# A change to a kernel

A Trainium2 kernel in raw Bass. Each change is traced through the code before it is run; then its result is given, and at the end why.

## The inputs

From the reference program:

~~~python
kernel_name = 'mk_gnn_resnorm_d2_gnn_r8_616a2f'
~~~

The reference program's inputs, by name, type and shape:

~~~text
x: float32 [12500, 16]
src: int32 [400000]
dst: int32 [400000]
edge_attr_3: float32 [400000, 3]
edge_attr_48: float32 [400000, 48]
L0_gnn_fc0_w1: float32 [48, 48]
L0_gnn_fc0_b1: float32 [48]
L0_gnn_fc0_w2: float32 [48, 320]
L0_gnn_fc0_b2: float32 [320]
L0_gnn_fc1_w1: float32 [48, 48]
L0_gnn_fc1_b1: float32 [48]
L0_gnn_fc1_w2: float32 [48, 320]
L0_gnn_fc1_b2: float32 [320]
L0_gnn_bn0_gs: float32 [16]
L0_gnn_bn0_bs: float32 [16]
L0_gnn_bn0_gv: float32 [4]
L0_gnn_bn1_gs: float32 [16]
L0_gnn_bn1_bs: float32 [16]
L1_gnn_W1: float32 [16, 64]
L1_gnn_b1: float32 [64]
L1_gnn_W2: float32 [64, 64]
L1_gnn_b2: float32 [64]
L1_gnn_W3: float32 [64, 16]
L1_gnn_b3: float32 [16]
~~~

## The kernel

This version passes the check below. Parts that the changes do not touch are left out, as marked.

~~~python
from contextlib import ExitStack
import concourse.bass as bass
from concourse import mybir
F32 = mybir.dt.float32
I32 = mybir.dt.int32
ALU = mybir.AluOpType
ACT = mybir.ActivationFunctionType
AX = mybir.AxisListType
N = 12500
E = 400000
P = 128
T = 5
R = 5
GE = P * T
NG = E // GE
ROUNDS = NG // R
W = 32
NP, NA = 125, 100
NS, NV, NC = 16, 4, 3
FE = 48
WN = NS * NS + NS * NV
FT = NS + NV * NC
# ... lines 23 to 28 stand in the diff
EPS = 1e-5
def at_least(eng, sem, value):
    if not isinstance(value, int) or value > 0:
        eng.wait_ge(sem, value)
def exists(g):
    return not isinstance(g, int) or 0 <= g < NG
# ... lines 35 to 42 left out
def group(s, j, off=0):
    return s * R + (j + off), (j + off) % R, s + ((j + off) // R + 1)
# ... lines 45 to 49 left out
    def sb(self, name, shape, dt=F32):
        return self.stack.enter_context(self.nc.sbuf_tensor(f"{self.stage}_{name}", shape, dt))
    def banks(self):
        return [self.stack.enter_context(self.nc.psum_tensor(f"{self.stage}_bank{i}", [P, 512], F32)) for i in range(8)]
    def sem(self, name):
        self.sems.append(self.nc.alloc_semaphore(f"{self.stage}_{name}"))
        return self.sems[-1]
# ... lines 57 to 61 left out
def linker(eng, sem):
    count = [0]
    def link(ins):
        count[0] += 1
        ins.then_inc(sem, 1)
        eng.wait_ge(sem, count[0])
    return link
def prepare(nc, d, k):
    with Scope(nc, "prep") as c:
# ... lines 71 to 80 left out
        low = c.sb("low", [NP, R])
# ... lines 82 to 89 left out
        loads, made, cleared, tables_zero = (c.sem(x) for x in ("loads", "made", "cleared", "tables_zero"))
# ... lines 91 to 94 left out
        w1_cleared = c.sem("w1_cleared")
        GP = NG // NP
        assert GP == R
        with nc.Block() as block:
            @block.sync
# ... lines 100 to 106 stand in the diff
                for acc, f in zip(d["acc"], ACC_F):
                    for table in acc:
                        sp.dma_start(table.rearrange("(p a) f -> p (a f)", p=P), zeros[:, 0:ACC_ROWS // P * f]).then_inc(tables_zero, 16)
                sp.wait_ge(bases, 1)
                sp.dma_start(d["base_f"].rearrange("o (q j) -> (o q) j", q=NP), basef[:, :]).then_inc(bases_out, 16)
                sp.dma_start(d["base_i"].rearrange("o (q j) -> (o q) j", q=NP), basei[:, :]).then_inc(bases_out, 16)
                sp.wait_ge(bases_out, 32)
                sp.dma_start(k["base"][:, :], d["base_f"].partition_broadcast(P).rearrange("q o g -> q (o g)")).then_inc(bases_in, 16)
                sp.dma_start(k["base_i"][:, :], d["base_i"]).then_inc(bases_in, 16)
                sp.wait_ge(units, 1)
                sp.dma_start(d["units"].rearrange("g p c -> (g p c)").rearrange("(q e) -> q e", q=NP), sq[:, :]).then_inc(units_out, 16)
                sp.wait_ge(bases_in, 32)
                sp.wait_ge(consts, 16 * len(k["loads"]))
                sp.wait_ge(tables_zero, 16 * sum(len(a) for a in d["acc"]))
# ... lines 121 to 128 stand in the diff
                nc.gpsimd.iota(pidx[:, :], [[0, 1]], base=0, channel_multiplier=1).then_inc(made, 1)
# ... lines 130 to 140 stand in the diff
                v.wait_ge(loads, 16)
                dst_g = dst_nat[:, :].rearrange("q (j e) -> q j e", j=R)
                link(nc.vector.tensor_copy(first[:, :], dst_g[:, :, 0]))
                link(nc.vector.tensor_scalar(basef[:, :], first[:, :], float(N - W), None, ALU.min))
                link(nc.vector.tensor_copy(basei[:, :], basef[:, :]))
                v.sem_inc(bases, 1)
# ... lines 147 to 152 left out
                nc.vector.tensor_reduce(bad[:, :], over[:, :], AX.X, ALU.add).then_inc(bad_ready, 1)
                v.wait_ge(ev_in, 16)
                link(nc.vector.tensor_tensor(sq[:, :], ev[:, :], ev[:, :], ALU.mult))
                nc.vector.tensor_reduce(norm[:, :], sq[:, :].rearrange("q (e c) -> q e c", c=NC), AX.X, ALU.add).then_inc(squares, 1)
                v.wait_ge(norms, 1)
                link(nc.vector.tensor_scalar(rnorm[:, :], rnorm[:, :], 1e-12, None, ALU.add))
# ... lines 159 to 171 stand in the diff
                link(nc.vector.tensor_scalar(k["flag"][:, :], ps[0][0:1, 0:1], 1.0, None, ALU.min))
            @block.scalar
            def _(act):
                act.wait_ge(squares, 1)
                nc.scalar.activation(rnorm[:, :], norm[:, :], ACT.Sqrt).then_inc(norms, 1)
# ... lines 177 to 183 stand in the diff
    table = d["between"] if second else d["x"]
# ... lines 185 to 197 stand in the diff
        dst_q = c.sb("dst_q", [P, R, 2 * P], I32)
# ... lines 199 to 223 stand in the diff
        x_ready = c.sem("x_ready")
        rows_in = [c.sem(f"rows_in{i}") for i in range(R)]
        w_made = c.sem("w_made")
        w_used = c.sem("w_used")
        sums = c.sem("sums")
        dots = c.sem("dots")
        x_full = c.sem("x_full")
# ... lines 231 to 239 stand in the diff
        tot_ready = c.sem("tot_ready")
        landed = [c.sem(f"landed{t}") for t in range(T)]
        landings = c.sem("landings")
        refills = c.sem("refills")
        asked = c.sem("asked")
        with nc.Block() as block:
            @block.sync
            def _(sp):
                def step(s, j):
                    g, slot, turn = group(s, j)
                    if windowed:
                        base = sp.value_load(k["base_i"][0:1, bass.ds(g, 1)], min_val=0, max_val=N - W)
                    if not windowed:
                        at_least(sp, w_used, (g - R + 1) * T)
                    at_least(sp, h_made, g - R + 1)
                    at_least(sp, same_ready, g - R + 1)
                    at_least(sp, idx_ready, g - R + 1)
                    at_least(sp, msg_ready, g - R + 1)
                    if windowed:
# ... lines 259 to 265 stand in the diff
                        sp.dma_start(dst_q[0:W, slot, P:2 * P], d["dst_rows"][one, 4:5, :].rearrange("o t e -> (o t) e")
                                     .to_broadcast([W, P])).then_inc(loaded[slot], 16)
                        sp.dma_start(win[:, slot, :], table[bass.ds(base, W), :]
                                     .unsqueeze(0).to_broadcast([4, W, row])).then_inc(loaded[slot], 16)
                    else:
                        sp.dma_start(dst_col[:, slot, :], d["dst_cols"][one].rearrange("o p t -> (o p) t")).then_inc(loaded[slot], 16)
                    sp.dma_start(src_row[:, slot, :], d["src_rows"][one].rearrange("o t e -> o (t e)")
# ... lines 273 to 285 stand in the diff
                        return
                    pool.wait_ge(loaded[slot], 16 * nloads * turn)
                    at_least(pool, w_used, (g - R + 1) * T)
                    pool.sem_inc(asked, 1)
# ... lines 290 to 293 left out
                def step(s, j):
                    g, slot, turn = group(s, j)
                    if not windowed:
                        gather(s, j, 1)
                    pool.wait_ge(tot_ready, g + 1)
                    pool.wait_ge(idx_ready, g + 1)
                    for t in range(T):
                        if not isinstance(g, int) or g > 0:
# ... lines 302 to 308 stand in the diff
                for t in range(T):
                    pool.wait_ge(landed[t], 16 * NG)
            @block.tensor
            def _(pe):
                def front(s, j, off):
                    g, slot, turn = group(s, j, off)
                    if not exists(g):
# ... lines 316 to 327 stand in the diff
                                         start=True, stop=True)
                        nc.tensor.matmul(mix_ps[:, 4 * row:5 * row], hot_t[:, slot, P:2 * P], win[:, slot, :],
                                         start=True, stop=True).then_inc(x_made, 1)
                def weights(s, j):
                    g, slot, turn = group(s, j)
# ... lines 333 to 339 stand in the diff
                    if not exists(g):
                        return
                    pe.wait_ge(same_ready, g + 1)
                    pe.wait_ge(msg_ready, g + 1)
                    at_least(pe, tot_ready, g)
                    if windowed:
                        ahead = g + 3
                        if isinstance(g, int):
# ... lines 348 to 357 stand in the diff
                    weights(s, j)
                    sum_same(s, j, -1)
                over_groups(pe, step)
                sum_same(ROUNDS - 1, R - 1, 0)
            @block.scalar
            def _(act):
                def front(s, j, off):
                    g, slot, turn = group(s, j, off)
                    if not exists(g):
# ... lines 367 to 381 stand in the diff
                    at_least(act, same_ready, g)
                    for t in range(T):
                        ins = nc.scalar.activation(apart[:, t * P:(t + 1) * P], src_row[:, slot, t * P:(t + 1) * P], ACT.Abs,
                                                   bias=src_col[:, slot, t:t + 1], scale=-1.0)
# ... lines 386 to 392 stand in the diff
                    if not exists(g):
# ... lines 394 to 422 stand in the diff
                    else:
                        v.wait_ge(rows_in[slot], 16 * T * turn)
                def dot(s, j, off):
                    g, slot, turn = group(s, j, off)
                    if not second or not exists(g):
                        return
                    if not windowed:
                        v.wait_ge(loaded[slot], 16 * nloads * turn)
                    rows_wait(g, slot, turn)
                    at_least(v, x_full, g)
                    nc.vector.tensor_tensor(vdot[:, :, :, :], xrow[:, slot, :, NS:FT].rearrange("p t (i c) -> p t i c", c=NC),
                                            unit[:, slot, :, :].unsqueeze(2).to_broadcast([P, T, NV, NC]), ALU.mult).then_inc(dots, 1)
                    v.wait_ge(dots, g + 1)
                    nc.vector.tensor_reduce(xrow[:, slot, :, NS:NS + NV], vdot[:, :, :, :], AX.X, ALU.add).then_inc(x_full, 1)
                def step(s, j):
                    g, slot, turn = group(s, j)
                    if second:
# ... lines 440 to 487 stand in the diff
    with Scope(nc, f"sum{stage}{'w' if windowed else 'g'}") as c:
        src_col = c.sb("src_col", [P, R, T], I32)
        dst_col = c.sb("dst_col", [P, R, T], I32)
        rel = c.sb("rel", [P, R, T])
        rows = c.sb("rows_got", [P, R, T, f])
        hot = c.sb("hot", [P, R if windowed else 1, T, nodes])
        bank = c.banks()
# ... lines 495 to 501 left out
        hot_ready = c.sem("hot_ready")
        made = c.sem("made")
# ... lines 504 to 506 left out
        with nc.Block() as block:
            @block.sync
            def _(sp):
                def step(s, j):
                    g, slot, turn = group(s, j)
                    one = bass.ds(g, 1)
                    at_least(sp, made if windowed else emptied, g - R + 1)
                    sp.sem_inc(refills, 1)
                    if table is not None:
                        sp.dma_start(src_col[:, slot, :], d["src_cols"][one].rearrange("o p t -> (o p) t")).then_inc(src_in[slot], 16)
                over_groups(sp, step)
            @block.scalar
            def _(act):
                def step(s, j):
                    g, slot, turn = group(s, j)
                    at_least(act, hot_ready if windowed else emptied, g - R + 1)
                    act.sem_inc(dst_asked, 1)
                    act.dma_start(dst_col[:, slot, :], d["dst_cols"][bass.ds(g, 1)].rearrange("o p t -> (o p) t")).then_inc(dst_in[slot], 16)
                over_groups(act, step)
            if table is not None:
                @block.gpsimd
                def _(pool):
                    def step(s, j):
                        g, slot, turn = group(s, j)
                        pool.wait_ge(src_in[slot], 16 * turn)
                        at_least(pool, made if windowed else emptied, g - R + 1)
                        pool.sem_inc(asked, 1)
# ... lines 534 to 538 left out
            else:
                @block.gpsimd
                def _(pool):
                    pool.sem_inc(asked, 1)
            def sum_tiles(out, slot, hot_slot):
                for t in range(T):
                    left = k["ones"][:, 0:f] if table is None else rows[:, slot, t, :]
                    mm = nc.tensor.matmul(out, left, hot[:, hot_slot, t, :], start=(t == 0), stop=(t == T - 1))
                return mm
            if windowed:
                @block.tensor
                def _(pe):
                    def step(s, j):
                        g, slot, turn = group(s, j)
                        pe.wait_ge(hot_ready, g + 1)
                        if table is not None:
                            pe.wait_ge(got[slot], 16 * T * turn)
                        at_least(pe, added, g - R + 1)
                        sum_tiles(bank[slot][0:f, 0:W], slot, slot).then_inc(made, 1)
# ... lines 558 to 560 left out
                    def one_hot(s, j, off):
                        g, slot, turn = group(s, j, off)
                        if not exists(g):
                            return
                        v.wait_ge(dst_in[slot], 16 * turn)
                        nc.vector.tensor_scalar(rel[:, slot, :], dst_col[:, slot, :], k["base"][:, bass.ds(g, 1)], None,
                                                ALU.subtract).then_inc(rel_ready, 1)
                        v.wait_ge(rel_ready, g + 1)
                        at_least(v, made, g - R + 1)
                        nc.vector.tensor_tensor(hot[:, slot, :, :], k["iota_w"][:, :].unsqueeze(1).to_broadcast([P, T, W]),
                                                rel[:, slot, :].unsqueeze(2).to_broadcast([P, T, W]), ALU.is_equal).then_inc(hot_ready, 1)
# ... lines 572 to 646 left out
                nc.tensor.matmul(ps[0][0:NP, 0:NS], k["ones"][0:NP, 0:NP], part[:, 0:NS], start=True, stop=True).then_inc(sums_total, 1)
                pe.wait_ge(squares_ready, 1)
                nc.tensor.matmul(ps[1][0:NP, 0:NS + NV], k["ones"][0:NP, 0:NP], part[:, :], start=True, stop=True).then_inc(squares_total, 1)
# ... lines 650 to 709 left out
            mm = nc.tensor.matmul(ps[i % 2][0:f, q * NP:(q + 1) * NP], rows[:, 4 * i + q, :], k["ident"][0:NP, 0:NP], start=True, stop=True)
# ... lines 711 to 726 left out
        deg = c.sb("deg", [NP, NA])
        part = c.sb("part", [NP, NS])
        mean = c.sb("mean", [NP, NS])
        rows = c.sb("rows_out", [NP, NA, NS])
        ps = c.banks()
        tab_in = [c.sem(f"tab_in{t}") for t in range(T)]
        dve, x_in, deg_out, deg_in, sums_ready, sums_total, root_asked, root_ready, rows_ready, rows_stored, made, copied = (
            c.sem(x) for x in ("dve", "x_in", "deg_out", "deg_in", "sums_ready", "sums_total", "root_asked", "root_ready",
                               "rows_ready", "rows_stored", "made", "copied"))
# ... lines 736 to 750 left out
                    nc.tensor.matmul(ps[2 + i][0:NP, 0:NS], k["ones"][0:NP, 0:NP], part[:, :], start=True, stop=True).then_inc(sums_total, 1)
# ... lines 752 to 805 left out
def gcn_nodes(nc, d, k, layer):
    fin = (NS, HID)[layer]
    fout = (HID, NS)[layer]
    wts, bias = k["W"][layer], k["b"][layer]
    TB = 4
    NB = NA // TB
    with Scope(nc, f"gcn{layer}") as c:
# ... lines 813 to 815 left out
        rows = c.sb("rows_out", [NP, NA, NS]) if layer else hid
        ps = c.banks()
        z_made, z_used, turned, turned_out, third_made, third_used, dve, rows_ready, rows_stored, made, copied = (
            c.sem(x) for x in ("z_made", "z_used", "turned", "turned_out", "third_made", "third_used", "dve",
                               "rows_ready", "rows_stored", "made", "copied"))
        hid_ready = c.sem("hid_ready")
        with nc.Block() as block:
# ... lines 823 to 833 left out
                        mm = nc.tensor.matmul(ps[2 + i % 2][0:HID, q * NP:(q + 1) * NP], hid[:, i * TB + q, :], k["ident"][0:NP, 0:NP], start=True, stop=True)
# ... lines 835 to 838 left out
                        mm = nc.tensor.matmul(ps[4 + i % 2][0:NP, q * NS:(q + 1) * NS], hidT[:, i % 2, q * NP:(q + 1) * NP], k["W"][2][:, :], start=True, stop=True)
# ... lines 840 to 843 left out
                        mm = nc.tensor.matmul(ps[i % 2][0:NP, q * HID:(q + 1) * HID], by_node(k["aggT"], fin, i * TB + q), wts[:, :], start=True, stop=True)
# ... lines 845 to 859 left out
            def _(v):
                link = linker(v, dve)
                def table_rows(i):
                    v.wait_ge(third_made, i + 1)
                    tiles = slice(i * TB, (i + 1) * TB)
                    nc.vector.tensor_tensor(rows[:, tiles, :], ps[4 + i % 2][0:NP, 0:TB * NS].rearrange("p (a f) -> p a f", a=TB),
                                            k["dis"][:, tiles].unsqueeze(2).to_broadcast([NP, TB, NS]), ALU.mult).then_inc(rows_ready, 1)
                for i in range(NB):
# ... lines 868 to 871 left out
                    ins = nc.vector.tensor_tensor(tmp[:, b, :, :], ps[b][0:NP, 0:TB * HID].rearrange("p (a f) -> p a f", a=TB), dis, ALU.mult)
                    ins.then_inc(z_used, 1)
                    v.wait_ge(z_used, i + 1)
                    link(nc.vector.tensor_tensor(tmp[:, b, :, :], tmp[:, b, :, :], bias[:, :].unsqueeze(1).to_broadcast([NP, TB, HID]), ALU.add))
                    if layer == 0:
                        nc.vector.scalar_tensor_tensor(hid[:, tiles, :], tmp[:, b, :, :], 0.0, dis, ALU.max, ALU.mult).then_inc(rows_ready, 1)
# ... lines 878 to 884 left out
def last_norm(nc, d, k, out):
    TB = 25
    with Scope(nc, "last") as c:
# ... lines 888 to 892 left out
        made, dve, root_asked, root_ready, y_ready, stored = (c.sem(x) for x in ("made", "dve", "root_asked", "root_ready", "y_ready", "stored"))
        with nc.Block() as block:
            @block.tensor
            def _(pe):
                for i in range(NA // TB):
                    for q in range(TB):
                        mm = nc.tensor.matmul(ps[i][0:NP, q * NS:(q + 1) * NS], by_node(k["aggT"], NS, i * TB + q), k["ident"][0:NS, 0:NS],
                                              start=True, stop=True)
                    mm.then_inc(made, 1)
# ... lines 902 to 906 left out
            def _(v):
                link = linker(v, dve)
                for i in range(NA // TB):
                    v.wait_ge(made, i + 1)
                    tiles = slice(i * TB, (i + 1) * TB)
                    ins = nc.vector.tensor_tensor(y[:, tiles, :], ps[i][0:NP, 0:TB * NS].rearrange("p (a f) -> p a f", a=TB),
# ... lines 913 to 916 left out
                def root():
                    v.sem_inc(root_asked, 1)
                    v.wait_ge(root_ready, 1)
                layer_norm(nc, v, link, sq, y, sq, stat, stat2, root)
                v.sem_inc(y_ready, 1)
# ... lines 922 to 926 left out
def build(nc, a, out):
    with ExitStack() as top:
        def sb(name, shape, dt=F32):
            return top.enter_context(nc.sbuf_tensor(name, shape, dt))
        def dram(name, shape, dt=F32):
            return nc.dram_tensor(name, shape, dt, kind="Internal").ap()
        d = {x: a[x] for x in ("x", "src_cols", "src_rows", "dst_cols", "dst_rows", "ev_cols", "ea_t")}
        d["acc"] = [[dram(f"acc{p}_{t}", (ACC_ROWS, ACC_F[p])) for t in range(T)] for p in range(2)]
        d["units"] = dram("units", (NG, P, T * NC))
        d["base_f"] = dram("base_f", (1, NG))
        d["base_i"] = dram("base_int", (1, NG), I32)
# ... lines 938 to 958 stand in the diff
        def either(program):
            flag = nc.values_load(k["flag"][0:1, 0:1], min_val=0, max_val=1)
            with nc.If(flag < 1):
                program(True)
            with nc.Else():
                program(False)
# ... lines 965 to 971 stand in the diff
                zeroed = c.sem("zeroed")
                with nc.Block() as block:
                    @block.vector
# ... lines 975 to 981 stand in the diff
            either(lambda windowed: sum_pass(nc, d, k, 1, d["gcn"][1], HID, windowed))
            gcn_nodes(nc, d, k, 1)
            either(lambda windowed: sum_pass(nc, d, k, 2, d["gcn"][2], NS, windowed))
            last_norm(nc, d, k, out)
_WEIGHTS = ["L0_gnn_fc0_w1", "L0_gnn_fc0_b1", "L0_gnn_fc1_w1", "L0_gnn_fc1_b1", "L0_gnn_bn0_gs", "L0_gnn_bn0_bs", "L0_gnn_bn0_gv",
            "L0_gnn_bn1_gs", "L0_gnn_bn1_bs", "L1_gnn_W1", "L1_gnn_b1", "L1_gnn_W2", "L1_gnn_b2", "L1_gnn_W3", "L1_gnn_b3"]
def lay_out(inputs):
    import numpy as np
    arrays = {name: np.ascontiguousarray(inputs[name]) for name in ["x", *_WEIGHTS]}
# ... lines 991 to 996 left out
    for i in range(2):
        w = np.concatenate([np.asarray(inputs[f"L0_gnn_fc{i}_w2"]), np.asarray(inputs[f"L0_gnn_fc{i}_b2"])[None]])
        if i == 0:
            scalars = w[:, :NS * NS].reshape(FE + 1, NS, NS).transpose(0, 2, 1)
            vectors = w[:, NS * NS:].reshape(FE + 1, NS, NV).transpose(0, 2, 1)
            w = np.concatenate([vectors, scalars], axis=1)
# ... lines 1003 to 1008 stand in the diff
    from concourse.bass_utils import run_bass_kernel_spmd
    nc = bacc.Bacc("TRN2", target_bir_lowering=False, num_devices=1)
    arrays = lay_out(inputs)
    a = {name: nc.dram_tensor(f"in_{name}", v.shape, mybir.dt.from_np(v.dtype), kind="ExternalInput").ap() for name, v in arrays.items()}
    out = nc.dram_tensor("out_nodes", (N, NS), F32, kind="ExternalOutput").ap()
# ... lines 1014 to 1016 left out
~~~

## The check

Each version is built for the chip and then run in the instruction-level simulator with its race detector on. The run must end, and the outputs must be finite and agree with the reference within bounds. A version can fail by a data race, a semaphore race, a deadlock, NaN or inf, wrong values, a read of memory that it has not written, or a refusal by the build. The simulator fills memory that was never written with NaN and refuses most reads of bytes that still belong to an earlier tile.

## Change 1, to the kernel above

~~~diff
--- before.py
+++ after.py
@@ -23,6 +23,9 @@
 ACC_ROWS = 99 * P
 ACC_F = (32, 16)
 HID = 64
+UP, LOW = 3, 64
+BITS = 22
+NB = -(-P // BITS)
 CH = 512
 NCH = -(-N // CH)
 AGG_COLS = NCH * CH
@@ -100,7 +103,7 @@
             def _(sp):
                 sp.dma_start(dst_nat[:, :], d["dst_cols"].rearrange("g p t -> (g p t)").rearrange("(q e) -> q e", q=NP)).then_inc(loads, 16)
                 sp.dma_start(ev[:, :], d["ev_cols"].rearrange("g p c -> (g p c)").rearrange("(q e) -> q e", q=NP)).then_inc(ev_in, 16)
-                sp.wait_ge(w1_cleared, 2)
+                sp.wait_ge(w1_cleared, 4)
                 for to, of in k["loads"]:
                     sp.dma_start(to, of).then_inc(consts, 16)
                 sp.wait_ge(cleared, 1)
@@ -121,8 +124,9 @@
                 sp.wait_ge(units_out, 16)
             @block.gpsimd
             def _(pool):
-                for w1 in k["w1"]:
+                for w1, b1 in zip(k["w1"], k["b1"]):
                     nc.gpsimd.memset(w1[:, :], 0.0).then_inc(w1_cleared, 1)
+                    nc.gpsimd.memset(b1[:, :], 1.0).then_inc(w1_cleared, 1)
                 nc.gpsimd.memset(zeros[:, :], 0.0).then_inc(cleared, 1)
                 nc.gpsimd.memset(k["ones"][:, :], 1.0).then_inc(made, 1)
                 nc.gpsimd.memset(k["ident"][:, :], 0.0).then_inc(made, 1)
@@ -130,11 +134,9 @@
                 nc.gpsimd.iota(iota_w[:, :], [[1, W]], base=0, channel_multiplier=0).then_inc(made, 1)
                 nc.gpsimd.iota(iota_c[:, :], [[1, CH]], base=0, channel_multiplier=0).then_inc(made, 1)
                 pool.wait_ge(made, 5)
-                nc.gpsimd.affine_select(out=k["earlier"][:, :], in_=k["ones"][:, :], compare_op=ALU.is_gt, fill=0.0,
-                                        base=0, pattern=[[-1, P]], channel_multiplier=1).then_inc(made, 1)
                 nc.gpsimd.affine_select(out=k["ident"][:, :], in_=k["ident"][:, :], compare_op=ALU.not_equal, fill=1.0,
                                         base=0, pattern=[[-1, P]], channel_multiplier=1).then_inc(made, 1)
-                pool.wait_ge(made, 7)
+                pool.wait_ge(made, 6)
             @block.vector
             def _(v):
                 link = linker(v, dve)
@@ -159,13 +161,14 @@
                 link(nc.vector.reciprocal(norm[:, :], rnorm[:, :]))
                 nc.vector.tensor_tensor(sq[:, :].rearrange("q (e c) -> q e c", c=NC), ev[:, :].rearrange("q (e c) -> q e c", c=NC),
                                         norm[:, :].unsqueeze(2).to_broadcast([NP, E // NP, NC]), ALU.mult).then_inc(units, 1)
-                v.wait_ge(made, 7)
+                v.wait_ge(made, 6)
                 nc.vector.tensor_copy(k["iota_w"][:, :], iota_w[:, :])
                 nc.vector.tensor_copy(k["iota_c"][:, :], iota_c[:, :])
                 link(nc.vector.tensor_scalar(k["spare"][:, :], pidx[:, :], float(N), None, ALU.add))
                 link(nc.vector.tensor_scalar(pmod[:, :], pidx[:, :], W - 1, None, ALU.bitwise_and))
                 link(nc.vector.tensor_copy(pmodf[:, :], pmod[:, :]))
                 nc.vector.tensor_reduce(k["quad"][:, :], k["ident"][:, :].rearrange("p (q i) -> p q i", q=4), AX.X, ALU.add)
+                nc.vector.tensor_reduce(k["fold"][:, :], k["ident"][:, :].rearrange("p (q i) -> p i q", q=4), AX.X, ALU.add)
                 v.wait_ge(bases_in, 32)
                 link(nc.vector.tensor_scalar(k["base_p"][:, :], k["base"][:, :], pmodf[:, 0:1], None, ALU.add))
                 v.wait_ge(bad_sum, 1)
@@ -177,7 +180,7 @@
             @block.tensor
             def _(pe):
                 pe.wait_ge(bad_ready, 1)
-                pe.wait_ge(made, 7)
+                pe.wait_ge(made, 6)
                 nc.tensor.matmul(ps[0][0:NP, 0:1], k["ones"][0:NP, 0:NP], bad[:, :], start=True, stop=True).then_inc(bad_sum, 1)
 def message_pass(nc, d, k, second, windowed):
     nin, nout = (NS + NV, NS) if second else (NS, NV + NS)
@@ -185,13 +188,16 @@
     row = FT if second else NS
     acc = d["acc"][second]
     accw = ACC_F[second]
-    sent = NS if second else FT + 1
     at = 0 if second else NV
-    msgw = NS if second else NV + FT + 1
+    ones_at = nout + NV * NC
+    bits_at = at + accw
+    full = accw if second else accw + NB
+    msgw = at + full
     w1, w2, b1 = k["w1"][second], k["w2"][second], k["b1"][second]
-    nloads = 7 if windowed else 5
+    count_dst = second and windowed
+    nloads = 8 if windowed else 6
     with Scope(nc, f"pass{second}{'w' if windowed else 'g'}") as c:
-        ea = c.sb("ea", [FE, R, GE])
+        ea = c.sb("ea", [P, R, UP * P])
         src_row = c.sb("src_row", [P, R, GE], I32)
         src_col = c.sb("src_col", [P, R, T], I32)
         unit = c.sb("unit", [P, R, T, NC])
@@ -199,25 +205,32 @@
         dst_col = c.sb("dst_col", [P, R, T], I32)
         win = c.sb("win", [P, R, row])
         win_q = c.sb("win_q", [P, R, 4, row])
+        off_node = c.sb("off_node", [P, 2 * P])
         hot_t = c.sb("hot_t", [P, R, 2 * P])
+        counts = c.sb("counts", [P, R])
         xrow = c.sb("xrow", [P, R, T, row])
         vdot = c.sb("vdot", [P, T, NV, NC])
-        hT = c.sb("hT", [FE + 1, R, GE])
+        hT = c.sb("hT", [P, R, UP * P])
         apart = c.sb("apart", [P, GE])
         same = c.sb("same", [P, R, GE])
         prod = c.sb("prod", [P, T, nout, nin])
         msg = c.sb("msg", [P, R, T, msgw])
-        junk = c.sb("junk", [P, GE])
+        places = c.sb("places", [P, T, NB])
         dup = c.sb("dup", [P, T])
-        delta = c.sb("delta", [P, T])
+        delta = c.sb("delta", [P, R, T])
         shift = c.sb("shift", [P, T])
         idx = c.sb("idx", [P, R, T], I32)
-        tot = c.sb("tot", [P, R, T, accw])
+        tot = c.sb("tot", [P, R, T, full])
         bank = c.banks()
-        w_ps, h_ps, mix_ps = bank[0:T], bank[T:T + 2], bank[T + 2]
+        w_ps, h_ps, mix_ps, deg_ps = bank[0:T], bank[T], bank[T + 1], bank[T + 2]
         loaded = [c.sem(f"loaded{i}") for i in range(R)]
         preset = c.sem("preset")
+        cleared = c.sem("cleared")
+        off_ready = c.sem("off_ready")
         hot_ready = c.sem("hot_ready")
+        win_ready = c.sem("win_ready")
+        deg_made = c.sem("deg_made")
+        deg_added = c.sem("deg_added")
         h_made = c.sem("h_made")
         h_ready = c.sem("h_ready")
         x_made = c.sem("x_made")
@@ -231,9 +244,9 @@
         msg_ready = c.sem("msg_ready")
         apart_ready = c.sem("apart_ready")
         same_ready = c.sem("same_ready")
+        places_ready = c.sem("places_ready")
         dups = c.sem("dups")
-        step_a = c.sem("step_a")
-        step_b = c.sem("step_b")
+        shifted = c.sem("shifted")
         idx_ready = c.sem("idx_ready")
         idx_kept = c.sem("idx_kept")
         tot_made = c.sem("tot_made")
@@ -259,7 +272,9 @@
                         at_least(sp, x_made, g - R + 1)
                     sp.sem_inc(refills, 1)
                     one = bass.ds(g, 1)
-                    sp.dma_start(ea[:, slot, :], d["ea_t"][one].rearrange("o f e -> (o f) e")).then_inc(loaded[slot], 16)
+                    sp.dma_start(ea[0:FE, slot, :], d["ea_t"][one].rearrange("o f e -> (o f) e")[:, 0:UP * P]).then_inc(loaded[slot], 16)
+                    sp.dma_start(ea[LOW:LOW + FE, slot, 0:GE - UP * P], d["ea_t"][one].rearrange("o f e -> (o f) e")[:, UP * P:GE]
+                                 ).then_inc(loaded[slot], 16)
                     if windowed:
                         sp.dma_start(dst_q[:, slot, 0:P], d["dst_rows"][one, 0:4, :].rearrange("o t e -> (o t) e")
                                      .unsqueeze(1).to_broadcast([4, W, P])).then_inc(loaded[slot], 16)
@@ -273,13 +288,12 @@
                                  .to_broadcast([P, GE])).then_inc(loaded[slot], 16)
                     sp.dma_start(src_col[:, slot, :], d["src_cols"][one].rearrange("o p t -> (o p) t")).then_inc(loaded[slot], 16)
                     sp.dma_start(unit[:, slot, :, :], d["units"][one].rearrange("o p c -> (o p) c")).then_inc(loaded[slot], 16)
+                sp.wait_ge(cleared, 2)
                 over_groups(sp, step)
             @block.gpsimd
             def _(pool):
-                nc.gpsimd.memset(hT[:, :, :], 1.0).then_inc(preset, 1)
-                nc.gpsimd.memset(msg[:, :, :, :], 1.0).then_inc(preset, 1)
-                nc.gpsimd.memset(tot[:, :, :, :], 0.0).then_inc(preset, 1)
-                nc.gpsimd.memset(hot_t[:, :, :], 0.0).then_inc(preset, 1)
+                nc.gpsimd.memset(ea[:, :, :], 0.0).then_inc(cleared, 1)
+                nc.gpsimd.memset(dst_q[:, :, :], -W - P).then_inc(cleared, 1)
                 def gather(s, j, off):
                     g, slot, turn = group(s, j, off)
                     if not exists(g):
@@ -302,7 +316,7 @@
                             pool.wait_ge(landed[t], 16 * g)
                             pool.sem_inc(landings, 1)
                         pool.indirect_dma_start(acc[t], bass.IndirectOffsetOnAxis(ap=idx[:, slot, t:t + 1], axis=0),
-                                                tot[:, slot, t, :], None, compute_op=ALU.add).then_inc(landed[t], 16)
+                                                tot[:, slot, t, 0:accw], None, compute_op=ALU.add).then_inc(landed[t], 16)
                 if not windowed:
                     gather(0, 0, 0)
                 over_groups(pool, step)
@@ -316,12 +330,14 @@
                         return
                     pe.wait_ge(loaded[slot], 16 * nloads * turn)
                     at_least(pe, h_ready, g)
-                    for half in range(2):
-                        mm = nc.tensor.matmul(h_ps[half][:, 0:GE // 2], w1[:, :], ea[:, slot, half * GE // 2:(half + 1) * GE // 2],
-                                              start=True, stop=True)
-                    mm.then_inc(h_made, 1)
+                    nc.tensor.matmul(h_ps[:, 0:UP * P], w1[:, :], ea[:, slot, :], start=True, stop=True).then_inc(h_made, 1)
                     if windowed:
                         pe.wait_ge(hot_ready, g + 1)
+                        pe.wait_ge(win_ready, g + 1)
+                        if count_dst:
+                            at_least(pe, deg_added, g)
+                            nc.tensor.matmul(deg_ps[0:1, 0:W], counts[:, slot:slot + 1], k["fold"][:, :],
+                                             start=True, stop=True).then_inc(deg_made, 1)
                         at_least(pe, x_ready, g)
                         at_least(pe, tot_ready, g - 2)
                         nc.tensor.matmul(mix_ps[:, 0:4 * row], hot_t[:, slot, 0:P], win_q[:, slot, :, :].rearrange("p q f -> p (q f)"),
@@ -333,7 +349,8 @@
                     pe.wait_ge(h_ready, g + 1)
                     for t in range(T):
                         at_least(pe, w_used, (g - 1) * T + t + 1)
-                        nc.tensor.matmul(w_ps[t][:, 0:nin * nout], hT[:, slot, t * P:(t + 1) * P], w2[:, :],
+                        low, col = (0, t) if t < UP else (LOW, t - UP)
+                        nc.tensor.matmul(w_ps[t][:, 0:nin * nout], hT[low:low + FE + 1, slot, col * P:(col + 1) * P], w2[low:low + FE + 1, :],
                                          start=True, stop=True).then_inc(w_made, 1)
                 def sum_same(s, j, off):
                     g, slot, turn = group(s, j, off)
@@ -348,10 +365,12 @@
                             ahead = min(ahead, NG)
                         pe.wait_ge(x_ready, ahead)
                     for t in range(T):
-                        mm = nc.tensor.matmul(mix_ps[:, 256 + t * accw:256 + t * accw + sent], same[:, slot, t * P:(t + 1) * P],
-                                              msg[:, slot, t, at:at + sent], start=True, stop=True)
+                        mm = nc.tensor.matmul(mix_ps[:, 256 + t * full:256 + (t + 1) * full], same[:, slot, t * P:(t + 1) * P],
+                                              msg[:, slot, t, at:at + full], start=True, stop=True)
                     mm.then_inc(tot_made, 1)
-                pe.wait_ge(preset, 4)
+                pe.wait_ge(cleared, 2)
+                if not second:
+                    pe.wait_ge(preset, 3)
                 front(0, 0, 0)
                 def step(s, j):
                     front(s, j, 1)
@@ -367,15 +386,24 @@
                         return
                     act.wait_ge(h_made, g + 1)
                     at_least(act, w_made, (g - R + 1) * T)
-                    for half in range(2):
-                        ins = nc.scalar.activation(hT[0:FE, slot, half * GE // 2:(half + 1) * GE // 2], h_ps[half][0:FE, 0:GE // 2],
-                                                   ACT.Relu, bias=b1[:, 0:1])
-                    ins.then_inc(h_ready, 1)
+                    nc.scalar.activation(hT[:, slot, :], h_ps[:, 0:UP * P], ACT.Relu, bias=b1[:, 0:1]).then_inc(h_ready, 1)
                     if windowed:
                         act.wait_ge(x_made, g + 1)
                         at_least(act, w_used, (g - R + 1) * T)
                         nc.scalar.activation(xrow[:, slot, :, :].rearrange("p t f -> p (t f)"), mix_ps[:, 0:T * row],
                                              ACT.Copy).then_inc(x_ready, 1)
+                def one_hot(s, j, off):
+                    g, slot, turn = group(s, j, off)
+                    if not windowed or not exists(g):
+                        return
+                    act.wait_ge(loaded[slot], 16 * nloads * turn)
+                    at_least(act, hot_ready, g)
+                    at_least(act, x_made, g - R + 1)
+                    nc.scalar.activation(off_node[:, :], dst_q[:, slot, :], ACT.Abs, bias=k["base_p"][:, bass.ds(g, 1)],
+                                         scale=-1.0).then_inc(off_ready, 1)
+                    act.wait_ge(off_ready, g + 1)
+                    nc.scalar.activation(hot_t[:, slot, :], off_node[:, :], ACT.Relu, bias=1.0, scale=-1.0,
+                                         accum_out=counts[:, slot:slot + 1] if count_dst else None).then_inc(hot_ready, 1)
                 def equal(s, j):
                     g, slot, turn = group(s, j)
                     act.wait_ge(loaded[slot], 16 * nloads * turn)
@@ -386,7 +414,9 @@
                     ins.then_inc(apart_ready, 1)
                     act.wait_ge(apart_ready, g + 1)
                     at_least(act, tot_made, g - R + 1)
-                    at_least(act, idx_ready, g - R + 1)
+                    if not second:
+                        at_least(act, idx_ready, g - R + 1)
+                        nc.scalar.activation(delta[:, slot, :], src_col[:, slot, :], ACT.Identity, bias=k["spare"][:, 0:1], scale=-1.0)
                     nc.scalar.activation(same[:, slot, :], apart[:, :], ACT.Relu, bias=1.0, scale=-1.0).then_inc(same_ready, 1)
                 def sums_out(s, j, off):
                     g, slot, turn = group(s, j, off)
@@ -394,29 +424,57 @@
                         return
                     act.wait_ge(tot_made, g + 1)
                     at_least(act, landings, (g - R + 1) * T)
-                    nc.scalar.activation(tot[:, slot, :, 0:sent], mix_ps[:, 256:256 + T * accw].rearrange("p (t f) -> p t f", t=T)[:, :, 0:sent],
+                    if not second:
+                        at_least(act, idx_ready, g - R + 1)
+                    nc.scalar.activation(tot[:, slot, :, :].rearrange("p t f -> p (t f)"), mix_ps[:, 256:256 + T * full],
                                          ACT.Copy).then_inc(tot_ready, 1)
-                act.wait_ge(preset, 4)
+                one_hot(0, 0, 0)
+                one_hot(0, 1, 0)
                 front(0, 0, 0)
                 def step(s, j):
                     front(s, j, 1)
+                    one_hot(s, j, 2)
                     equal(s, j)
                     sums_out(s, j, -1)
                 over_groups(act, step)
                 sums_out(ROUNDS - 1, R - 1, 0)
             @block.vector
             def _(v):
-                def one_hot(s, j, off):
+                def window(s, j, off):
                     g, slot, turn = group(s, j, off)
                     if not windowed or not exists(g):
                         return
                     v.wait_ge(loaded[slot], 16 * nloads * turn)
                     at_least(v, x_made, g - R + 1)
-                    nc.vector.tensor_scalar(hot_t[:, slot, 0:P], dst_q[:, slot, 0:P], k["base_p"][:, bass.ds(g, 1)], None, ALU.is_equal)
-                    nc.vector.tensor_scalar(hot_t[0:W, slot, P:2 * P], dst_q[0:W, slot, P:2 * P], k["base_p"][0:W, bass.ds(g, 1)],
-                                            None, ALU.is_equal)
                     nc.vector.tensor_tensor(win_q[:, slot, :, :], win[:, slot, :].unsqueeze(1).to_broadcast([P, 4, row]),
-                                            k["quad"][:, :].unsqueeze(2).to_broadcast([P, 4, row]), ALU.mult).then_inc(hot_ready, 1)
+                                            k["quad"][:, :].unsqueeze(2).to_broadcast([P, 4, row]), ALU.mult).then_inc(win_ready, 1)
+                def degrees(s, j):
+                    g, slot, turn = group(s, j)
+                    base = v.value_load(k["base_i"][0:1, bass.ds(g, 1)], min_val=0, max_val=N - W)
+                    v.wait_ge(deg_made, g + 1)
+                    at_least(v, deg_added, g)
+                    nodes = k["aggT"][0:1, bass.ds(base, W)]
+                    nc.vector.tensor_tensor(nodes, nodes, deg_ps[0:1, 0:W], ALU.add).then_inc(deg_added, 1)
+                def rows_to_add(s, j, off):
+                    g, slot, turn = group(s, j, off)
+                    if not exists(g):
+                        return
+                    at_least(v, landings, (g - R + 1) * T)
+                    if second:
+                        nc.vector.tensor_copy(idx[:, slot, :], k["rows"][:, bass.ds(g * T, T)]).then_inc(idx_ready, 1)
+                        return
+                    v.wait_ge(tot_ready, g + 1)
+                    nc.vector.tensor_tensor(places[:, :, :], tot[:, slot, :, accw:full], k["before"][:, :].unsqueeze(1).to_broadcast([P, T, NB]),
+                                            ALU.mult).then_inc(places_ready, 1)
+                    v.wait_ge(places_ready, g + 1)
+                    nc.vector.tensor_reduce(dup[:, :], places[:, :, :], AX.X, ALU.add).then_inc(dups, 1)
+                    v.wait_ge(dups, g + 1)
+                    nc.vector.scalar_tensor_tensor(shift[:, :], dup[:, :], k["limit"][:, 0:1], delta[:, slot, :],
+                                                   ALU.is_ge, ALU.mult).then_inc(shifted, 1)
+                    v.wait_ge(shifted, g + 1)
+                    nc.vector.tensor_tensor(idx[:, slot, :], shift[:, :], src_col[:, slot, :], ALU.add).then_inc(idx_ready, 1)
+                    v.wait_ge(idx_ready, g + 1)
+                    nc.vector.tensor_copy(k["rows"][:, bass.ds(g * T, T)], idx[:, slot, :]).then_inc(idx_kept, 1)
                 def rows_wait(g, slot, turn):
                     if windowed:
                         v.wait_ge(x_ready, g + 1)
@@ -440,48 +498,38 @@
                         v.wait_ge(x_full, g + 1)
                     else:
                         rows_wait(g, slot, turn)
-                    at_least(v, sums, g)
+                    at_least(v, msg_ready if second else sums, g)
                     for t in range(T):
                         v.wait_ge(w_made, g * T + t + 1)
                         nc.vector.tensor_tensor(prod[:, t, :, :], w_ps[t][:, 0:nin * nout].rearrange("p (o i) -> p o i", i=nin),
                                                 xrow[:, slot, t, 0:nin].unsqueeze(1).to_broadcast([P, nout, nin]),
                                                 ALU.mult).then_inc(w_used, 1)
-                    one_hot(s, j, 2)
+                    window(s, j, 2)
+                    if count_dst:
+                        degrees(s, j)
                     dot(s, j, 1)
+                    rows_to_add(s, j, 0 if second else -1)
                     v.wait_ge(loaded[slot], 16 * nloads * turn)
-                    at_least(v, landings, (g - R + 1) * T)
-                    if second:
-                        nc.vector.tensor_copy(idx[:, slot, :], k["rows"][:, bass.ds(g * T, T)]).then_inc(idx_ready, 1)
-                    else:
-                        v.wait_ge(same_ready, g + 1)
-                        nc.vector.tensor_scalar(delta[:, :], src_col[:, slot, :], -1.0, k["spare"][:, 0:1], ALU.mult, ALU.add)
-                        for t in range(T):
-                            ins = nc.vector.tensor_tensor_reduce(junk[:, t * P:(t + 1) * P], same[:, slot, t * P:(t + 1) * P], k["earlier"][:, :],
-                                                                 1.0, 0.0, ALU.mult, ALU.add, dup[:, t:t + 1])
-                        ins.then_inc(dups, 1)
                     v.wait_ge(w_used, (g + 1) * T)
                     at_least(v, tot_made, g - R + 1)
-                    nc.vector.tensor_reduce(msg[:, slot, :, 0:nout], prod[:, :, :, :].rearrange("p t o i -> p (t o) i")
-                                            .rearrange("p (t o) i -> p t o i", t=T), AX.X, ALU.add).then_inc(sums, 1)
+                    nc.vector.tensor_reduce(msg[:, slot, :, 0:nout], prod[:, :, :, :], AX.X, ALU.add).then_inc(msg_ready if second else sums, 1)
                     if not second:
-                        v.wait_ge(dups, g + 1)
-                        nc.vector.scalar_tensor_tensor(shift[:, :], dup[:, :], 0.0, delta[:, :], ALU.is_gt, ALU.mult).then_inc(step_a, 1)
-                    v.wait_ge(sums, g + 1)
-                    if second:
-                        v.sem_inc(msg_ready, 1)
-                    else:
+                        v.wait_ge(sums, g + 1)
                         nc.vector.tensor_tensor(msg[:, slot, :, nout:nout + NV * NC].rearrange("p t (i c) -> p t i c", c=NC),
                                                 msg[:, slot, :, 0:NV].unsqueeze(3).to_broadcast([P, T, NV, NC]),
                                                 unit[:, slot, :, :].unsqueeze(2).to_broadcast([P, T, NV, NC]), ALU.mult).then_inc(msg_ready, 1)
-                        v.wait_ge(step_a, g + 1)
-                        nc.vector.tensor_tensor(idx[:, slot, :], shift[:, :], src_col[:, slot, :], ALU.add).then_inc(idx_ready, 1)
-                        v.wait_ge(idx_ready, g + 1)
-                        nc.vector.tensor_copy(k["rows"][:, bass.ds(g * T, T)], idx[:, slot, :]).then_inc(idx_kept, 1)
-                v.wait_ge(preset, 4)
-                one_hot(0, 0, 0)
-                one_hot(0, 1, 0)
+                if not second:
+                    nc.vector.memset(msg[:, :, :, ones_at:ones_at + 1], 1.0).then_inc(preset, 1)
+                    nc.vector.memset(msg[:, :, :, ones_at + 1:bits_at], 0.0).then_inc(preset, 1)
+                    for slot in range(R):
+                        ins = nc.vector.tensor_copy(msg[:, slot, :, bits_at:msgw], k["powers"][:, :].unsqueeze(1).to_broadcast([P, T, NB]))
+                    ins.then_inc(preset, 1)
+                window(0, 0, 0)
+                window(0, 1, 0)
                 dot(0, 0, 0)
                 over_groups(v, step)
+                if not second:
+                    rows_to_add(ROUNDS - 1, R - 1, 0)
 def sum_pass(nc, d, k, stage, table, f, windowed):
     agg = k["aggT"]
     nodes = W if windowed else CH
@@ -938,21 +986,23 @@
         d["between"] = dram("between", (N, FT))
         d["degree"] = dram("degree", (1, N))
         d["gcn"] = [dram(f"gcn{i}", (N, f)) for i, f in enumerate((NS, HID, NS))]
-        k = {"ones": sb("ones", [P, P]), "ident": sb("ident", [P, P]), "earlier": sb("earlier", [P, P]),
+        k = {"ones": sb("ones", [P, P]), "ident": sb("ident", [P, P]), "fold": sb("fold", [P, W]),
+             "powers": sb("powers", [P, NB]), "before": sb("before", [P, NB]), "limit": sb("limit", [P, 1]),
              "iota_w": sb("iota_wf", [P, W]), "iota_c": sb("iota_cf", [P, CH]), "quad": sb("quad", [P, 4]),
              "spare": sb("spare", [P, 1]), "base": sb("base", [P, NG]), "base_p": sb("base_p", [P, NG]),
              "base_i": sb("base_i", [1, NG], I32), "flag": sb("flag", [1, 1], I32), "rows": sb("rows", [P, NG * T], I32),
              "rcount": sb("rcount", [NP, NA]), "x1": sb("x1", [NP, NA, NS]), "dis": sb("dis", [NP, NA]),
-             "w1": [sb(f"fc{i}_w1", [FE, P]) for i in range(2)], "w2": [sb(f"fc{i}_w2", [FE + 1, WN]) for i in range(2)],
-             "b1": [sb(f"fc{i}_b1", [FE, 1]) for i in range(2)],
+             "w1": [sb(f"fc{i}_w1", [P, P]) for i in range(2)], "w2": [sb(f"fc{i}_w2", [P, WN]) for i in range(2)],
+             "b1": [sb(f"fc{i}_b1", [P, 1]) for i in range(2)],
              "W": [sb("W1", [NS, HID]), sb("W2", [HID, HID]), sb("W3", [HID, NS])],
              "b": [sb("b1", [NP, HID]), sb("b2", [NP, HID]), sb("b3", [NP, NS])],
              "bn0_gs": sb("bn0_gs", [NP, NS]), "bn0_bs": sb("bn0_bs", [NP, NS]), "bn0_gv": sb("bn0_gv", [NP, NV]),
              "bn1_gs": sb("bn1_gs", [NP, NS]), "bn1_bs": sb("bn1_bs", [NP, NS])}
         row = lambda ap, n: ap.rearrange("(o f) -> o f", o=1).to_broadcast([NP, n])
-        k["loads"] = [(k["w1"][i][:, 0:FE], a[f"L0_gnn_fc{i}_w1"]) for i in range(2)]
-        k["loads"] += [(k["w2"][i][:, :], a[f"w2_{i}"]) for i in range(2)]
-        k["loads"] += [(k["b1"][i][:, :], a[f"L0_gnn_fc{i}_b1"].rearrange("(f o) -> f o", o=1)) for i in range(2)]
+        k["loads"] = [(k["w1"][i][at:at + FE, at:at + FE], a[f"L0_gnn_fc{i}_w1"]) for i in range(2) for at in (0, LOW)]
+        k["loads"] += [(k["w2"][i][at:at + FE + 1, :], a[f"w2_{i}"]) for i in range(2) for at in (0, LOW)]
+        k["loads"] += [(k["b1"][i][at:at + FE, :], a[f"L0_gnn_fc{i}_b1"].rearrange("(f o) -> f o", o=1)) for i in range(2) for at in (0, LOW)]
+        k["loads"] += [(k[x][:, :], a[x]) for x in ("powers", "before", "limit")]
         k["loads"] += [(k["W"][i][:, :], a[f"L1_gnn_W{i + 1}"]) for i in range(3)]
         k["loads"] += [(k["b"][i][:, :], row(a[f"L1_gnn_b{i + 1}"], (HID, HID, NS)[i])) for i in range(3)]
         k["loads"] += [(k[x][:, :], row(a[f"L0_gnn_{x}"], NV if x == "bn0_gv" else NS)) for x in ("bn0_gs", "bn0_bs", "bn0_gv", "bn1_gs", "bn1_bs")]
@@ -965,7 +1015,6 @@
         prepare(nc, d, k)
         either(lambda windowed: message_pass(nc, d, k, 0, windowed))
         mean_nodes(nc, d, k)
-        either(lambda windowed: message_pass(nc, d, k, 1, windowed))
         with nc.sbuf_tensor("aggT", [HID, AGG_COLS], F32) as agg:
             k["aggT"] = agg
             with Scope(nc, "zero") as c:
@@ -975,7 +1024,11 @@
                     def _(v):
                         nc.vector.memset(agg[:, :], 0.0).then_inc(zeroed, 1)
                         v.wait_ge(zeroed, 1)
-            either(lambda windowed: sum_pass(nc, d, k, "deg", None, 1, windowed))
+            def second_pass(windowed):
+                message_pass(nc, d, k, 1, windowed)
+                if not windowed:
+                    sum_pass(nc, d, k, "deg", None, 1, False)
+            either(second_pass)
             first_norm(nc, d, k)
             either(lambda windowed: sum_pass(nc, d, k, 0, d["gcn"][0], NS, windowed))
             gcn_nodes(nc, d, k, 0)
@@ -1003,6 +1056,10 @@
         else:
             w = w.reshape(FE + 1, NS + NV, NS).transpose(0, 2, 1)
         arrays[f"w2_{i}"] = np.ascontiguousarray(w.reshape(FE + 1, WN))
+    e, b = np.arange(P)[:, None], np.arange(NB)[None, :]
+    arrays["powers"] = np.where(e // BITS == b, 2.0 ** (BITS - 1 - e % BITS), 0.0).astype(np.float32)
+    arrays["before"] = np.where(e // BITS == b, 1.0, np.where(e // BITS > b, 2.0 ** BITS, 0.0)).astype(np.float32)
+    arrays["limit"] = (2.0 ** (BITS - e % BITS)).astype(np.float32)
     return arrays
 def kernel(**inputs):
     import concourse.bacc as bacc
~~~

### Trace

1. The hunks, in order.
 - Constants: `UP, LOW = 3, 64`, `BITS = 22`, `NB = 6`.
 - `prepare`: `b1` is memset to 1.0, `w1_cleared` goes to 4, `earlier` is removed, `made` goes from 7 to 6, and `k["fold"]` is added.
 - Pass sizes: `full` is 38 (first) or 16 (second), `msgw` is 42 or 16, `nloads` is 8 or 6. `ea` and `hT` become [128, 5, 384]. New buffers are `off_node`, `counts` and `places`.
 - Banks: `h_ps` is bank 5, `mix_ps` 6, `deg_ps` 7.
 - New semaphores: `cleared`, `off_ready`, `win_ready`, `deg_made`, `deg_added`, `places_ready`, `shifted`.
 - SP: two `ea` loads and a wait on `cleared`. Pool: memsets of `ea` and `dst_q`, and a scatter of columns `0:accw`.
 - PE: one h matmul, a degree matmul in `front`, and row halves in `weights`.
 - ACT: a `one_hot`, and `delta` in `equal`. DVE: `window`, `degrees`, `rows_to_add`.
 - `build`: new constants and loads; the second pass moves inside `aggT`; the separate windowed degree pass goes.
 - `lay_out`: `powers`, `before`, `limit`.

2. Do the counts in `prepare` close? Two rounds of two memsets give `w1_cleared` 4, matching `sp.wait_ge(w1_cleared, 4)`, so the loads overwrite cleared bytes in order. `made` gets five increments (ones, ident, three iotas) and then the ident select, giving 6. All three waits say 6. `fold` reads `ident` after that wait; it gives 1 where p % 32 == w, shape [128, 32].

3. Is the hidden layer fully written? `w1` is zero outside two 48 by 48 blocks. `ea` is zeroed by Pool, and SP waits for `cleared` 2 before its loads, so the unloaded columns 256:384 of the low half hold zeros. Rows 48 and 112 of `hT` become relu(0 + 1) = 1, the bias rows. `w2[low:low+49]` is loaded at 0 and at 64. Row tiles start at 0 or 64, both legal start partitions. Bank t always sees the same row tile, so the Trainium skill's page on PSUM, which warns that different row tiles must not write one bank at once, is respected.

4. Does `mix_ps` fit? x uses 5 × 28 = 140 columns at most, below 256. The sums reach 256 + 190 = 446, below 512. `msg` in the first pass has computed columns 0:32, 1.0 at 32, zeros at 33:36 and powers at 36:42. That is three `preset` increments, which PE awaits as 3.

5. Is the duplicate test right? The own block contributes `2^(21 - e % 22)` plus smaller bits for later edges, which stays under `limit = 2^(22 - e % 22)`. One earlier equal edge reaches the limit, and an earlier block contributes at least 2^22. Block sums stay under 2^22, so they are exact in fp32. The strictly-earlier rule is kept.

6. Are the first pass's deferred rows ordered? At DVE step g, `rows_to_add(s, j, -1)` waits for `tot_ready` g, which ACT gives in its step g through `sums_out(g-1)`. That needs PE `sum_same(g-1)`, which follows `weights(g)`. `weights(g)` needs `w_used` of group g-1 only, and x for g+1 needs `win_ready` from DVE step g-1. Nothing there waits on the part of DVE step g behind the wait. At g = 0 the call has group -1 and returns; after the loop the last group is done. Reuse of `tot` is held by `landings` and `idx_ready` g-R+1 on ACT, that of `delta` by `idx_ready` g-R+1, and `idx` by `landings`.

7. Is the ACT one-hot sound? `dst_q` rows 32:128 of the fifth tile stay at -160, so |base_p - dst| is at least 160 and Relu gives 0. `off_node` is rewritten only after `hot_ready` g. `hot_t` and `counts` slots are rewritten only after `x_made` g-R+1, and the degree matmul precedes that one on PE, whose matmuls complete in program order, as the Trainium skill's tensor engine page says.

8. Can the degree handshake run? Second pass, windowed, so `count_dst` is true. In PE `front` stands `at_least(pe, deg_added, g)` before the degree matmul, where g includes the offset.
 - `front(0, 0, 0)`: g = 0, no wait; the degree matmul raises `deg_made` to 1, and then the x matmuls run.
 - PE step 0 begins with `front(s, j, 1)`: g = 1. After the h matmul, `hot_ready` 2 and `win_ready` 2 can come from the calls before the loops (`one_hot(0, 1, 0)` and `window(0, 1, 0)`). PE then waits for `deg_added` >= 1.
 - Only `weights(s, j)`, the next call in that same PE step, increments `w_made` for group 0.

9. Who brings `deg_added` to 1? `degrees(0, 0)` on DVE, called in its step 0 after `window(s, j, 2)`. Before it stands the loop over tiles with `v.wait_ge(w_made, g * T + t + 1)`, for g = 0 a wait for `w_made` >= 1. No matmul of `weights(0)` has been issued, because PE is held in `front` for group 1. DVE waits for `w_made`, PE for `deg_added`: a closed cycle at the first step.

10. Could another path break it? `deg_added` has one increment, the add in `degrees`. `w_made` has one, in `weights`. No `degrees` or `weights` call stands before the loops; DVE has only `window(0,0,0)`, `window(0,1,0)` and `dot(0,0,0)`. `at_least` skips the wait only for an int value of zero or less, and here it is 1. Each engine's stream is in program order at waits, so the cycle does not depend on timing. A middle trip has the same shape: PE step 7 wants `deg_added` 8, while DVE step 7 wants `w_made` 36 first.

11. Is the windowed branch taken? `with nc.If(flag < 1): program(True)` selects it when no group exceeds the window. The bad-group lines are left out in part, as are the inputs; 640 edges against a 32-node window with about 32 edges per node suggests sorted destinations span near 20 nodes, so it is the likely branch. In the other branch `count_dst` is false and the handshake is absent.

12. Does space close now that the pass lies beside `aggT`? `aggT` takes 25 × 512 × 4 = 51,200 bytes. The pass takes near 70 KiB and the constants near 35 KiB, far below the roughly 208 KiB usable. `limit`, `powers` and `before` are loaded before their first read.

13. Weighing: the first pass, duplicate test and hidden layer all close. The fault met first is the cycle between `at_least(pe, deg_added, g)` in a `front` that runs one group ahead and `degrees(s, j)` behind the `w_made` waits. It holds on every schedule of the windowed second pass. The forecast is a deadlock there.

Verdict before the run: it deadlocks (chance of passing: 4 in 100).

### Result

The version deadlocked.

~~~text
DeadlockException: Deadlock detected!
simulate(): machine quiescent with 44 timeline(s) still parked — deadlock:
  core 0 I-5418: parked on SemWait { wait: SyncWait { sync_type: semaphore, id: 128, ant_name: Some("pass1w_same_ready"), wait_mode: sem_ge_reg, wait_value: None, wait_reg: Some("SP_tmp_5412") }, receive_overhead_ns: 0 }
  core 0 I-5812: parked on SemWait { wait: SyncWait { sync_type: semaphore, id: 135, ant_name: Some("pass1w_tot_ready"), wait_mode: sem_ge_imm, wait_value: Some(1), wait_reg: None }, receive_overhead_ns: 8 }
  core 0 I-6256: parked on SemWait { wait: SyncWait { sync_type: semaphore, id: 111, ant_name: Some("pass1w_deg_added"), wait_mode: sem_ge_imm, wait_value: Some(1), wait_reg: None }, receive_overhead_ns: 29 }
  core 0 I-6805: parked on SemWait { wait: SyncWait { sync_type: semaphore, id: 114, ant_name: Some("pass1w_x_made"), wait_mode: sem_ge_imm, wait_value: Some(2), wait_reg: None }, receive_overhead_ns: 8 }
[cut]
~~~

## Trying a fix

Steps 8 to 10 name this fault: I-6256 is PE parked in `front` of group 1 on `pass1w_deg_added` >= 1, the increment that `degrees(0, 0)` owes from behind the `w_made` waits. The repair must run `degrees` before those waits.

~~~diff
--- before.py
+++ after.py
@@ -500,4 +500,6 @@
                         rows_wait(g, slot, turn)
                     at_least(v, msg_ready if second else sums, g)
+                    if count_dst:
+                        degrees(s, j)
                     for t in range(T):
                         v.wait_ge(w_made, g * T + t + 1)
@@ -506,6 +508,4 @@
                                                 ALU.mult).then_inc(w_used, 1)
                     window(s, j, 2)
-                    if count_dst:
-                        degrees(s, j)
                     dot(s, j, 1)
                     rows_to_add(s, j, 0 if second else -1)
~~~

At DVE step g, `deg_made` g + 1 comes from the PE front of group g, one step before `weights` of g. The `x_full` wait already implies it, since the x matmuls follow the degree matmul. The next front then gets `deg_added` g + 1 and reaches `weights`. No count or buffer changes, and one bank still serves one engine at a time. The remaining risk is a fault later in the second pass, which this deadlock hid. Chance of passing: 83 in 100.

The patched version passed the check.

The pass shows that every trip of the branches that ran closes and that no fault stood behind the deadlock in this check; the patched version was not run on a chip. It cures the fault. The degree add now precedes the group's products, so the products can no longer start ahead of it. "The repair must run `degrees` before those waits" is too strong: issuing the degree matmul, together with its wait for `deg_added`, behind `weights(s, j)` on PE would also break the cycle.

## Why change 1 failed

The deciding rule comes from the code: each engine stops at its waits, so the increments behind them never issue. Before the change, `message_pass` had no such handshake: the windowed degree pass ran on its own, and `at_least(pe, added, g - R + 1)` with a bank per slot left PE five groups of slack. The Trainium skill's page on debugging hangs names unsatisfiable semaphore waits as a cause, so a chip would hang too (not run).

The trace in hindsight. The forecast of a deadlock was right. Steps 8 to 10 decided it, and recounted, step 10's middle trip agrees: 8, and 7 × 5 + 1 = 36.

Step 11 rested on left-out flag lines and inputs; the `pass1w` names in the message settle that the windowed branch ran. The loop helper `over_groups` is also left out, but the three printed wait values (Pool, PE and ACT) match a first trip at group 0; the value in SP's I-5418 is held in a register and is not printed. No DVE wait stands in the part of the message that is printed, so that DVE is parked on `w_made` follows from the code. Step 6's claim that the first pass runs fits a run that reached the second pass, and the patched version's pass bears it out.

To carry over. When work with a cross-engine handshake is put into a helper that one engine calls a group ahead, write out both engines' first loop step and check that the answering increment does not sit behind a wait for something the first engine issues later.
